# Pacing of the per-expert indirect gathers and scatters on the Pool DMA queue

A Trainium2 kernel in raw Bass, reviewed for correctness before it was run.

## The reference

~~~python
import numpy as np
import jax
import jax.numpy as jnp
def _softmax(x, axis=-1):
    return jax.nn.softmax(x, axis=axis)
def _gelu(x):
    return jax.nn.gelu(x, approximate=True)
def _silu(x):
    return jax.nn.silu(x)
def _sigmoid(x):
    return jax.nn.sigmoid(x)
def _layernorm(x, axis=-1, eps=1e-05):
    m = jnp.mean(x, axis=axis, keepdims=True)
    v = jnp.var(x, axis=axis, keepdims=True)
    return (x - m) / jnp.sqrt(v + eps)
def _scatter_add(tgt, idx, src, axis=0):
    return tgt.at[idx].add(src)
def _segment_sum(src, seg, n):
    return jax.ops.segment_sum(src, seg, n)
kernel_name = 'mk_prb_d1_jaxref_r8_05ca56'
def setup_inputs(seed: int=0):
    np.random.seed(seed)
    _w = jnp.asarray
    def _L0_attn_setup():
        import jax, jax.numpy as jnp
        import numpy as np
        EPS = 1e-06
        def _causal_depthwise_conv(x, conv_w, conv_b):
            B, L, d = x.shape
            lhs = jnp.transpose(x, (0, 2, 1))
            out = jax.lax.conv_general_dilated(lhs, conv_w, window_strides=(1,), padding=[(3, 0)], feature_group_count=d, dimension_numbers=('NCH', 'OIH', 'NCH'))
            out = out + conv_b[None, :, None]
            return jnp.transpose(out, (0, 2, 1))
        key = jax.random.key(seed)
        ks = jax.random.split(key, 8)
        B, L, d = (4, 512, 128)
        x = jax.random.normal(ks[0], (B, L, d), dtype=jnp.float32)
        conv_w = jax.random.normal(ks[1], (d, 1, 4), dtype=jnp.float32) * 0.02
        conv_b = jnp.zeros((d,), dtype=jnp.float32)
        lim = 1.0 / np.sqrt(d)
        W_r = jax.random.uniform(ks[2], (d, d), jnp.float32, -lim, lim)
        b_r = jax.random.uniform(ks[3], (d,), jnp.float32, -lim, lim)
        W_i = jax.random.uniform(ks[4], (d, d), jnp.float32, -lim, lim)
        b_i = jax.random.uniform(ks[5], (d,), jnp.float32, -lim, lim)
        log_a = jnp.full((d,), 7.5, dtype=jnp.float32)
        W_out = jax.random.uniform(ks[6], (d, d), jnp.float32, -lim, lim)
        gamma = jnp.ones((d,), dtype=jnp.float32)
        return {'x': x, 'conv_w': conv_w, 'conv_b': conv_b, 'W_r': W_r, 'b_r': b_r, 'W_i': W_i, 'b_i': b_i, 'log_a': log_a, 'W_out': W_out, 'gamma': gamma}
    _L0_attn_in = _L0_attn_setup()
    def _L0_ffn_setup():
        import math
        import jax, jax.numpy as jnp
        import numpy as np
        B, S, D, F, E = (8, 256, 128, 512, 8)
        CAPACITY_FACTOR = 1.0
        key = jax.random.key(seed)
        k1, k2, k3, k4 = jax.random.split(key, 4)
        x = jax.random.normal(k1, (B, S, D), dtype=jnp.float32)
        Wr = jax.random.normal(k2, (D, E), dtype=jnp.float32) * (1.0 / math.sqrt(D))
        W1 = jax.random.normal(k3, (E, D, F), dtype=jnp.float32) * (1.0 / math.sqrt(D))
        W2 = jax.random.normal(k4, (E, F, D), dtype=jnp.float32) * (1.0 / math.sqrt(F))
        return {'x': x, 'Wr': Wr, 'W1': W1, 'W2': W2}
    _L0_ffn_in = _L0_ffn_setup()
    _d = {'L0_attn_x': _L0_attn_in['x'], 'L0_attn_conv_w': _L0_attn_in['conv_w'], 'L0_attn_conv_b': _L0_attn_in['conv_b'], 'L0_attn_W_r': _L0_attn_in['W_r'], 'L0_attn_b_r': _L0_attn_in['b_r'], 'L0_attn_W_i': _L0_attn_in['W_i'], 'L0_attn_b_i': _L0_attn_in['b_i'], 'L0_attn_log_a': _L0_attn_in['log_a'], 'L0_attn_W_out': _L0_attn_in['W_out'], 'L0_attn_gamma': _L0_attn_in['gamma'], 'L0_ffn_Wr': _L0_ffn_in['Wr'], 'L0_ffn_W1': _L0_ffn_in['W1'], 'L0_ffn_W2': _L0_ffn_in['W2']}
    _x0 = _d['L0_attn_x']
    _d['L0_attn_x'] = jax.random.normal(jax.random.fold_in(jax.random.key(seed), 1), (16, 256, 128), dtype=_x0.dtype)
    del _x0
    return _d
def reference(L0_attn_x, L0_attn_conv_w, L0_attn_conv_b, L0_attn_W_r, L0_attn_b_r, L0_attn_W_i, L0_attn_b_i, L0_attn_log_a, L0_attn_W_out, L0_attn_gamma, L0_ffn_Wr, L0_ffn_W1, L0_ffn_W2):
    def _L0_attn_ref(x, conv_w, conv_b, W_r, b_r, W_i, b_i, log_a, W_out, gamma):
        import jax, jax.numpy as jnp
        import numpy as np
        EPS = 1e-06
        def _causal_depthwise_conv(x, conv_w, conv_b):
            B, L, d = x.shape
            lhs = jnp.transpose(x, (0, 2, 1))
            out = jax.lax.conv_general_dilated(lhs, conv_w, window_strides=(1,), padding=[(3, 0)], feature_group_count=d, dimension_numbers=('NCH', 'OIH', 'NCH'))
            out = out + conv_b[None, :, None]
            return jnp.transpose(out, (0, 2, 1))
        B, L, d = x.shape
        x_conv = _causal_depthwise_conv(x, conv_w, conv_b)
        r_t = jax.nn.sigmoid(x_conv @ W_r.T + b_r)
        i_t = jax.nn.sigmoid(x_conv @ W_i.T + b_i)
        a_base = jax.nn.sigmoid(log_a)
        a_t = a_base[None, None, :] ** (8.0 * r_t)
        inp = i_t * x_conv
        scale = jnp.sqrt(jnp.clip(1.0 - a_t * a_t, 0.0))
        def step(h, ab):
            a, b = ab
            h = a * h + b
            return (h, h)
        xs = (jnp.moveaxis(a_t, 1, 0), jnp.moveaxis(scale * inp, 1, 0))
        h0 = jnp.zeros((B, d), dtype=x.dtype)
        _, hs = jax.lax.scan(step, h0, xs)
        out = jnp.moveaxis(hs, 0, 1)
        out = out @ W_out.T
        rms = jax.lax.rsqrt(jnp.mean(out * out, axis=-1, keepdims=True) + EPS)
        return out * rms * gamma
    def _L0_ffn_ref(x, Wr, W1, W2):
        import math
        import jax, jax.numpy as jnp
        import numpy as np
        B, S, D, F, E = (8, 256, 128, 512, 8)
        CAPACITY_FACTOR = 1.0
        b, s, d = x.shape
        t = b * s
        cap = max(math.ceil(t * CAPACITY_FACTOR / E), 1)
        xf = x.reshape(t, d)
        probs = jax.nn.softmax(xf.astype(jnp.float32) @ Wr, axis=-1)
        eidx = jnp.argmax(probs, axis=-1)
        p_tok = jnp.take_along_axis(probs, eidx[:, None], axis=1)[:, 0]
        onehot = jax.nn.one_hot(eidx, E, dtype=jnp.int32)
        rank_all = jnp.cumsum(onehot, axis=0) - onehot
        rank = jnp.take_along_axis(rank_all, eidx[:, None], axis=1)[:, 0]
        keep = rank < cap
        slot = jnp.where(keep, rank, cap)
        dispatch = jnp.zeros((E, cap + 1), dtype=jnp.int32).at[eidx, slot].set(jnp.arange(t, dtype=jnp.int32))
        valid = jnp.zeros((E, cap + 1), dtype=bool).at[eidx, slot].set(keep)
        dispatch = dispatch[:, :cap]
        valid = valid[:, :cap]
        xe = xf[dispatch]
        h = jnp.maximum(jnp.einsum('ecd,edf->ecf', xe, W1), 0.0)
        ye = jnp.einsum('ecf,efd->ecd', h, W2)
        pe = p_tok[dispatch]
        ye = ye * (pe * valid.astype(ye.dtype))[:, :, None]
        y = jnp.zeros((t, d), dtype=x.dtype).at[dispatch.reshape(-1)].add(ye.reshape(E * cap, d).astype(x.dtype))
        return y.reshape(b, s, d)
    x = L0_attn_x
    xn = _layernorm(x, axis=-1)
    x = x + _L0_attn_ref(xn, L0_attn_conv_w, L0_attn_conv_b, L0_attn_W_r, L0_attn_b_r, L0_attn_W_i, L0_attn_b_i, L0_attn_log_a, L0_attn_W_out, L0_attn_gamma) + _L0_ffn_ref(xn, L0_ffn_Wr, L0_ffn_W1, L0_ffn_W2)
    return x
_drawn_inputs = setup_inputs
def setup_inputs(seed=0):
    import zlib
    import numpy as np
    out = dict(_drawn_inputs(seed))
    spreads = {'L0_attn_conv_b': (0.0, 0.1), 'L0_attn_log_a': (7.5, 0.2), 'L0_attn_gamma': (1.0, 0.2)}
    factors = {'L0_attn_W_r': 6.597, 'L0_attn_b_r': 8.0, 'L0_attn_b_i': 2.676}
    for name, (base, spread) in spreads.items():
        noise = np.random.default_rng([zlib.crc32(name.encode()), seed]).standard_normal(out[name].shape)
        drawn = base * np.exp(spread * noise) if base else spread * noise
        out[name] = jnp.asarray(drawn.astype(out[name].dtype))
    for name, factor in factors.items():
        out[name] = (out[name] * factor).astype(out[name].dtype)
    return out
~~~

## The kernel before

This version passed the check below.

Parts that the change does not touch are left out, as marked.

~~~python
from contextlib import ExitStack
import concourse.bass as bass
from concourse import mybir
F32 = mybir.dt.float32
I32 = mybir.dt.int32
F16 = mybir.dt.float16
F32R = mybir.dt.float32r
ALU = mybir.AluOpType
ACT = mybir.ActivationFunctionType
AX_X = mybir.AxisListType.X
P = 128
B, L, D = 16, 256, 128
T = B * L
E, F = 8, 512
CAP = T // E
C = 4
TC = T // C
SC = TC // L
NH = 8
HT = T // NH
NT = T // P
KF = F // P
WW = F + KF * D
ST = CAP // P
NS = E * ST
TAPS = 4
LN_EPS = 1e-5
RMS_EPS = 1e-6
LOGA_FLOOR = -20.0
ROUND = 1.5 * 2.0 ** 30
WR_T, WI_T, WO_T = 0, D, 2 * D
ROUTER = 3 * D
CONV_W = ROUTER + E
CONV_B, BIAS_R, BIAS_I, LOG_A = (CONV_W + TAPS + i for i in range(4))
NPAR = LOG_A + 1
def rglru_moe_kernel(nc, x, params, gamma, weights, xn_rows, y_rows, out):
# ... lines 37 to 44 left out
    with ExitStack() as ctx:
        def sb(name, shape, dt=F32):
            return ctx.enter_context(nc.sbuf_tensor(name, shape, dt))
        def psum(name):
            return ctx.enter_context(nc.psum_tensor(name, [P, 512], F32))
        def sem(name):
            return ctx.enter_context(nc.semaphore(name))
# ... lines 52 to 109 left out
        zeros = sca[:, 0:TC]
        gathered = xn_tok
        hs = xnT
        attn = sca
        ybuf = dec
        bank = [psum(f"bank{i}") for i in range(8)]
        tp = [bank[0], bank[1]]
        conv_bank = [bank[2], bank[3]]
        gate = [bank[4], bank[5]]
        hbank = [bank[0], bank[1], bank[2]]
        xg_bank = bank[3]
        tb = bank[6]
        logits = bank[6][:, 0:NT * E]
        table = bank[6][:, 0:NS]
        before = bank[7][:, 0:E * NT]
        totals = bank[7][:, E * NT:E * NT + E]
        obank = [bank[4], bank[5], bank[7]]
        def tile_of(e, s):
            if e == E - 1 and s >= 1:
                return hbank[s - 1][:, 0:D]
            return tb[:, s * D:(s + 1) * D]
        UNITS = ((0, 4), (4, 4), (8, 8), (16, 8), (24, 8))
        NU = len(UNITS)
        x_in = [sem(f"x_in{u}") for u in range(NU)]
        par_in = sem("par_in")
        gam_in = sem("gam_in")
        w_in = [sem(f"w_in{e}") for e in range(E)]
        zeroed = sem("zeroed")
        zero_out = sem("zero_out")
        xn_out = sem("xn_out")
        eps_done = sem("eps_done")
        ident_done = sem("ident_done")
        fill = sem("fill")
        consts = sem("consts")
        masks = sem("masks")
        valued = sem("valued")
        diag_done = sem("diag_done")
        coef = sem("coef")
        lna_act = sem("lna_act")
        stat_done = sem("stat_done")
        std_done = sem("std_done")
        rstd_done = sem("rstd_done")
        nmr_done = sem("nmr_done")
        norm_dve = sem("norm_dve")
        norm_act = sem("norm_act")
        norm_pool = sem("norm_pool")
        tp_done = sem("tp_done")
        xnT_act = sem("xnT_act")
        xnT_dve = sem("xnT_dve")
        logits_done = sem("logits_done")
        route = sem("route")
        onehot_done = sem("onehot_done")
        run_done = sem("run_done")
        before_done = sem("before_done")
        shift_done = sem("shift_done")
        exp_done = sem("exp_done")
        hi_done = sem("hi_done")
        low_done = sem("low_done")
        table_done = sem("table_done")
        dump_done = sem("dump_done")
        idx_done = sem("idx_done")
        prob_done = sem("prob_done")
        conv_mm = sem("conv_mm")
        conv_act = sem("conv_act")
        conv_dve = sem("conv_dve")
        gate_mm = sem("gate_mm")
        gate_free = sem("gate_free")
        decay_done = sem("decay_done")
        square_done = sem("square_done")
        clip_done = sem("clip_done")
        scale_done = sem("scale_done")
        gated_done = sem("gated_done")
        input_done = sem("input_done")
        scan_done = sem("scan_done")
        o_mm = sem("o_mm")
        ssq_done = sem("ssq_done")
        rms_std = sem("rms_std")
        rms_done = sem("rms_done")
        attn_done = sem("attn_done")
        sum_done = sem("sum_done")
        gather_in = [sem(f"gather_in{e}") for e in range(E)]
        w_hi_done = sem("w_hi_done")
        w_lo_done = sem("w_lo_done")
        xg_tp = sem("xg_tp")
        xg_done = sem("xg_done")
        xg_lo_done = sem("xg_lo_done")
        h_mm = sem("h_mm")
        h_done = sem("h_done")
        y_mm = sem("y_mm")
        y_done = sem("y_done")
        scattered = sem("scattered")
        y_in = [sem(f"y_in{n}") for n in range(NH)]
        weighed = sem("weighed")
        final_done = sem("final_done")
        stored = sem("stored")
        block = ctx.enter_context(nc.Block())
        POOL_TILES = (2, 3, 6, 7, 10, 11, 14, 15, 18, 19, 23, 26, 27, 31)
        ACT_TILES = (0, 1, 4, 5, 8, 9, 13, 16, 17, 22, 25)
        DVE_TILES = (12, 20, 21, 24, 28, 29, 30)
        DVE_HALVES = (7,)
        PE_CONV = 3
        def normalised(eng, n):
            for done, mine in ((norm_dve, DVE_TILES), (norm_act, ACT_TILES), (norm_pool, POOL_TILES)):
                count = sum(t < 4 * (n + 1) for t in mine)
                if count:
                    eng.wait_ge(done, count)
        def transposed(eng, n):
            if n in DVE_HALVES:
                eng.wait_ge(xnT_dve, sum(m <= n for m in DVE_HALVES))
            else:
                eng.wait_ge(xnT_act, n + 1 - sum(m <= n for m in DVE_HALVES))
        def convolved(eng, n):
            if n < PE_CONV:
                eng.wait_ge(conv_act, n + 1)
            else:
                eng.wait_ge(conv_dve, TAPS * (1 + (n - PE_CONV + 1) // 2))
        PE_AFTER_TABLE = "gates0"
        PE_AT = {5: "project0", 7: "project6 project7"}
        PE_AFTER = {0: "gates1", 1: "gates2", 2: "gates3", 5: "project1 project2", 6: "project3 project4 project5"}
        ACT_AT = {0: "decay0", 1: "decay1", 2: "decay2", 3: "decay3", 4: "scale1 scale2 scale3",
                  6: "squares1 squares2", 7: "squares3 squares4 squares5 squares6 squares7"}
        ACT_AFTER = {0: "gates1", 1: "gates2", 2: "gates3", 3: "scale0", 5: "squares0"}
        DVE_AT = {4: "recur0", 6: "rows0"}
        DVE_LATE = {0: "taps3", 1: "gated0 clip0", 2: "gated1 clip1", 3: "gated2 clip2 gated3 clip3",
                    4: "recur1", 5: "recur2 recur3", 6: "rows1 rows2", 7: "rows3 rows4 rows5 rows6 rows7"}
        DVE_AFTER = {}
        def stages(plan, e, names):
            for word in plan.get(e, "").split():
                stage = word.rstrip("0123456789")
                names[stage](int(word[len(stage):]))
        @block.sync
        def _(sp):
            for u, (t0, nt) in enumerate(UNITS):
                sp.dma_start(tiles(x_tok, t0, nt), tile_rows(x_rows, t0, nt)).then_inc(x_in[u], 16)
            for e in range(2):
                sp.dma_start(w_raw[:, e, :], weights[:, e * WW:(e + 1) * WW]).then_inc(w_in[e], 16)
            for u, (t0, nt) in enumerate(UNITS):
                normalised(sp, (t0 + nt) // 4 - 1)
                sp.dma_start(own_rows(xn_rows, t0, nt), tiles(xn_tok, t0, nt)).then_inc(xn_out, 16)
            sp.wait_ge(zeroed, 1)
            for c in range(C):
                sp.dma_start(y_rows[c * TC:(c + 1) * TC, :].rearrange("(p j) d -> p (j d)", p=P),
                             zeros).then_inc(zero_out, 16)
            for e in range(2, E):
                sp.dma_start(w_raw[:, e, :], weights[:, e * WW:(e + 1) * WW]).then_inc(w_in[e], 16)
            sp.wait_ge(scattered, 16 * NS)
            for n in range(NH):
                sp.dma_start(tiles(ybuf, 4 * n, 4), own_rows(y_rows, 4 * n, 4)).then_inc(y_in[n], 16)
            for n in range(0, NH, 2):
                sp.wait_ge(final_done, n + 1)
                sp.dma_start(tile_rows(out_rows, 4 * n, 4), tiles(ybuf, 4 * n, 4)).then_inc(stored, 16)
            sp.wait_ge(stored, 16 * NH)
        @block.gpsimd
        def _(pool):
            g = nc.gpsimd
            exact = dict(allow_small_or_imprecise_dtypes=True)
            g.memset(eps[:, 0:1], LN_EPS).then_inc(eps_done, 1)
            g.memset(eps[:, 1:2], RMS_EPS).then_inc(eps_done, 1)
            g.memset(eps[:, 2:3], 0.25).then_inc(eps_done, 1)
            g.memset(ident[:, :], 0.0).then_inc(fill, 1)
            g.memset(ones[:, :], 1.0).then_inc(fill, 1)
            g.memset(later[:, :], 0.0).then_inc(fill, 1)
            pool.wait_ge(fill, 1)
            g.affine_select(out=ident[:, :], in_=ident[:, :], compare_op=ALU.not_equal, fill=1.0, base=0,
                            pattern=[[-1, P]], channel_multiplier=1).then_inc(ident_done, 1)
            pool.wait_ge(fill, 3)
            g.affine_select(out=later[:, :], in_=later[:, :], compare_op=ALU.is_ge, fill=-1.0, base=0,
                            pattern=[[1, P]], channel_multiplier=-1).then_inc(consts, 1)
            g.iota(tok_id[:, :], [[1, NT]], base=-T // 2, channel_multiplier=NT, **exact).then_inc(consts, 1)
            g.iota(block_id[:, :, :], [[P, ST], [0, NT]], base=0, channel_multiplier=0, **exact).then_inc(consts, 1)
            g.iota(slot_in[:, :], [[P, ST]], base=0, channel_multiplier=1, **exact).then_inc(consts, 1)
            g.iota(spare[:, :, :], [[CAP, E], [P, ST]], base=T // 2, channel_multiplier=1,
                   **exact).then_inc(consts, 1)
            def normalise(u):
                t0, nt = UNITS[u]
                pool.wait_ge(nmr_done, u + 1)
                for t in range(t0, t0 + nt):
                    if t in POOL_TILES:
                        g.tensor_scalar(xn_tok[:, t * D:(t + 1) * D], x_tok[:, t * D:(t + 1) * D], rstd[:, t:t + 1],
                                        nmr[:, t:t + 1], ALU.mult, ALU.add).then_inc(norm_pool, 1)
            def number(part):
                v0, v1 = part * P // 4, (part + 1) * P // 4
                g.iota(values[:, v0:v1, :], [[1, P // 4], [0, NT]], base=v0, channel_multiplier=0,
                       **exact).then_inc(valued, 1)
            number(0)
            normalise(0)
            number(1)
            normalise(1)
            pool.wait_ge(par_in, 16)
            pool.wait_ge(ident_done, 1)
            for k in range(TAPS):
                g.tensor_scalar(diag[:, k, :], ident[:, :], par[:, CONV_W + k:CONV_W + k + 1], 0.0, ALU.mult,
                                ALU.add).then_inc(diag_done, 1)
            normalise(2)
            normalise(3)
            normalise(4)
            number(2)
            number(3)
            def gather(e):
                for s in range(e * ST, (e + 1) * ST):
                    g.indirect_dma_start(gathered[:, s * D:(s + 1) * D], None, xn_rows,
                                         bass.IndirectOffsetOnAxis(ap=idx_in[:, s:s + 1], axis=0)
                                         ).then_inc(gather_in[e], 16)
            def scatter(e):
                for s in range(e * ST, (e + 1) * ST):
                    pool.wait_ge(y_done, s + 1 if e == E - 1 else ST * (e + 1))
                    g.indirect_dma_start(y_rows, bass.IndirectOffsetOnAxis(ap=idx_out[:, s:s + 1], axis=0),
                                         gathered[:, s * D:(s + 1) * D], None).then_inc(scattered, 16)
            pool.wait_ge(xn_out, 16 * NU)
            pool.wait_ge(tp_done, NH)
            pool.wait_ge(idx_done, 1)
            AHEAD = 4
            for e in range(AHEAD):
                gather(e)
            pool.wait_ge(idx_done, 2)
            pool.wait_ge(zero_out, 16 * C)
            for e in range(E):
                scatter(e)
                if e + AHEAD < E:
                    gather(e + AHEAD)
        @block.tensor
        def _(pe):
            mm = nc.tensor.matmul
            pe.wait_ge(ident_done, 1)
            for _ in range(24):
                mm(bank[7][:, 0:P], ident[:, :], ident[:, :], start=True, stop=True)
            def router(n):
                if n == 0:
                    pe.wait_ge(par_in, 16)
                transposed(pe, n)
                for t in range(4 * n, 4 * n + 4):
                    last = mm(logits[:, t * E:(t + 1) * E], xnT[:, t * P:(t + 1) * P],
                              par[:, ROUTER:ROUTER + E], start=True, stop=True)
                last.then_inc(logits_done, 1)
            for n in range(NH):
                normalised(pe, n)
                if n >= 2:
                    transposed(pe, n - 2)
                for i in range(4):
                    t = 4 * n + i
                    last = nc.tensor.transpose(tp[n % 2][:, i * P:(i + 1) * P],
                                               xn_tok[:, t * D:(t + 1) * D], ident[:, :])
                last.then_inc(tp_done, 1)
                if n >= 1:
                    router(n - 1)
            router(NH - 1)
            def conv(n, first, last_tap):
                if n == 0 and first == 0:
                    pe.wait_ge(diag_done, TAPS)
                elif n >= 2 and first == 0:
                    pe.wait_ge(conv_act, n - 1)
                cols = slice(n * HT, (n + 1) * HT)
                bnk = conv_bank[n % 2][:, :]
                src = xnT[:, cols].rearrange("d (s l) -> d s l", l=L)
                dst = bnk.rearrange("d (s l) -> d s l", l=L)
                for back in range(first, last_tap):
                    if back == 0:
                        ins = mm(bnk, diag[:, TAPS - 1, :], xnT[:, cols], start=True, stop=False)
                    else:
                        ins = mm(dst[:, :, back:], diag[:, TAPS - 1 - back, :], src[:, :, 0:L - back],
                                 start=False, stop=(back == TAPS - 1))
                if last_tap == TAPS:
                    ins.then_inc(conv_mm, 1)
            def gate_half(c, i):
                n = 4 * c + i
                convolved(pe, 2 * c + i % 2)
                if n >= 2:
                    pe.wait_ge(gate_free, n - 1)
                w = WR_T if i < 2 else WI_T
                mm(gate[n % 2][:, :], par[:, w:w + D], xc[:, c * TC + (i % 2) * HT:c * TC + (i % 2 + 1) * HT],
                   start=True, stop=True).then_inc(gate_mm, 1)
            def gates(c):
                for i in range(4):
                    gate_half(c, i)
            conv(0, 0, 2)
            pe.wait_ge(masks, 3)
            pe.wait_ge(consts, 5)
            mm(before, ones[:, :], offset[:, :], start=True, stop=False)
            pe.wait_ge(onehot_done, 1)
            mm(before, later[:, :], onehot[:, :, :].rearrange("p e t -> p (e t)"), start=False, stop=False)
            pe.wait_ge(run_done, 1)
            mm(before, ones[:, :], run[:, :, :].rearrange("p e t -> p (e t)"), start=False,
               stop=True).then_inc(before_done, 1)
            mm(totals, ones[:, :], run[:, :, NT - 1], start=True, stop=True).then_inc(before_done, 1)
            conv(0, 2, TAPS)
            conv(1, 0, 2)
            pe.wait_ge(shift_done, 1)
            pe.wait_ge(hi_done, 1)
            for t in range(NT):
                if t % (NT // 4) == 0:
                    pe.wait_ge(low_done, t // (NT // 4) + 1)
                last = mm(table, low_eq[:, :, t], hi_val[:, :, :, t].rearrange("p e s -> p (e s)"),
                          start=(t == 0), stop=(t == NT - 1))
            last.then_inc(table_done, 1)
            conv(1, 2, TAPS)
            conv(2, 0, TAPS)
            def turn(e):
                pe.wait_ge(gather_in[e], 16 * ST)
                if e == 0:
                    pe.wait_ge(conv_act, PE_CONV)
                else:
                    pe.wait_ge(xg_lo_done, e)
                for i in range(ST):
                    s = e * ST + i
                    last = nc.tensor.transpose(xg_bank[:, i * P:(i + 1) * P],
                                               gathered[:, s * D:(s + 1) * D], ident[:, :])
                last.then_inc(xg_tp, 1)
            def up(e):
                pe.wait_ge(xg_lo_done, e + 1)
                pe.wait_ge(w_lo_done, e + 1)
                for k in range(KF):
                    n = e * KF + k
                    if n >= 3:
                        pe.wait_ge(h_done, n - 2)
                    b = hbank[n % 3][:, :]
                    w = slice(k * P, (k + 1) * P)
                    mm(b, w_hi[:, e % 2, w], xg_hi[:, :], start=True, stop=False)
                    mm(b, w_hi[:, e % 2, w], xg_lo[:, :], start=False, stop=False)
                    mm(b, w_lo[:, e % 2, w], xg_hi[:, :], start=False, stop=True).then_inc(h_mm, 1)
            def down(e):
                if e == 0:
                    pe.wait_ge(idx_done, 2)
                else:
                    pe.wait_ge(y_done, ST * e)
                for s in range(ST):
                    for k in range(KF):
                        if s == 0:
                            pe.wait_ge(h_done, KF * e + k + 1)
                        last = mm(tile_of(e, s), h_sb[:, k * CAP + s * P:k * CAP + (s + 1) * P],
                                  w_raw[:, e, F + k * D:F + (k + 1) * D], start=(k == 0), stop=(k == KF - 1))
                    if s == ST - 1 or e == E - 1:
                        last.then_inc(y_mm, 1)
            def project(n):
                pe.wait_ge(scan_done, n // 2 + 1)
                if n >= 3:
                    pe.wait_ge(attn_done, 4 * (n - 2))
                else:
                    pe.wait_ge(gate_free, 4 * C)
                    pe.wait_ge(dump_done, 1)
                for i in range(4):
                    t = 4 * n + i
                    last = mm(obank[n % 3][:, i * D:(i + 1) * D], hs[:, t * P:(t + 1) * P],
                              par[:, WO_T:WO_T + D], start=True, stop=True)
                last.then_inc(o_mm, 1)
            names = {"gates": gates, "project": project}
            stages({0: PE_AFTER_TABLE}, 0, names)
            turn(0)
            up(0)
            for e in range(E):
                if e + 1 < E:
                    turn(e + 1)
                down(e)
                stages(PE_AT, e, names)
                if e + 1 < E:
                    up(e + 1)
                stages(PE_AFTER, e, names)
        @block.scalar
        def _(act):
            a = nc.scalar.activation
            act.dma_start(par[:, :], params).then_inc(par_in, 16)
            act.dma_start(gam[:, :], gamma.partition_broadcast(P)).then_inc(gam_in, 16)
            nc.scalar.preload_act_table_set("sqrt_and_others")
            def root(u):
                t0, nt = UNITS[u]
                if u == 0:
                    act.wait_ge(eps_done, 3)
                act.wait_ge(stat_done, (t0 + nt) // 2)
                a(std[:, t0:t0 + nt], stats[:, t0:t0 + nt, 2], ACT.Sqrt, bias=eps[:, 0:1],
                  scale=1.0 / D).then_inc(std_done, 1)
            def normalise(u):
                t0, nt = UNITS[u]
                act.wait_ge(nmr_done, u + 1)
                for t in range(t0, t0 + nt):
                    if t in ACT_TILES:
                        a(xn_tok[:, t * D:(t + 1) * D], x_tok[:, t * D:(t + 1) * D], ACT.Identity,
                          scale=rstd[:, t:t + 1], bias=nmr[:, t:t + 1]).then_inc(norm_act, 1)
            def untile(n):
                act.wait_ge(tp_done, n + 1)
                a(xnT[:, n * HT:(n + 1) * HT], tp[n % 2][:, :], ACT.Copy).then_inc(xnT_act, 1)
            root(0)
            root(1)
            normalise(0)
            normalise(1)
            untile(0)
            root(2)
            untile(1)
            normalise(2)
            root(3)
            untile(2)
            normalise(3)
            root(4)
            untile(3)
            normalise(4)
            untile(4)
            untile(5)
            untile(6)
            nc.scalar.preload_act_table_set("natural_log_exp_and_others")
            act.wait_ge(coef, 1)
            a(lna[:, 1:2], lna[:, 0:1], ACT.Exp, scale=-1.0).then_inc(lna_act, 1)
            act.wait_ge(shift_done, 1)
            a(shifted[:, :, :], shifted[:, :, :], ACT.Exp).then_inc(exp_done, 1)
            def biased(n):
                act.wait_ge(conv_mm, n + 1)
                a(xc[:, n * HT:(n + 1) * HT], conv_bank[n % 2][:, :], ACT.Identity,
                  bias=par[:, CONV_B:CONV_B + 1]).then_inc(conv_act, 1)
            def gates(c):
                if c == 0:
# ... lines 517 to 819 left out
def kernel(**inputs):
# ... lines 821 to 837 left out
    args = [nc.dram_tensor(n, v.shape, mybir.dt.from_np(v.dtype), kind="ExternalInput").ap()
            for n, v in arrays.items()]
    xn_rows = nc.dram_tensor("xn_rows", (T, D), F32, kind="Internal").ap()
    y_rows = nc.dram_tensor("y_rows", (2 * T, D), F32, kind="Internal").ap()
    out = nc.dram_tensor("out_0", (B, L, D), F32, kind="ExternalOutput").ap()
# ... lines 843 to 846 left out
~~~

## The change

The change bounds how many indirect DMAs the Pool engine has outstanding while it moves expert tiles in and out. Before each gather after the first two, Pool waits until the completion count says that the gather two places earlier has landed. Each scatter does the same on `scattered`. The existing completion semaphores are reused, so that descriptor pressure falls without any change to what the other engines wait for.

~~~diff
--- before.py
+++ after.py
@@ -306,14 +306,20 @@
             number(2)
             number(3)
             def gather(e):
                 for s in range(e * ST, (e + 1) * ST):
+                    if s % ST >= 2:
+                        pool.wait_ge(gather_in[e], 16 * (s % ST - 1))
+                    elif s >= 2:
+                        pool.wait_ge(gather_in[e - 1], 16 * (ST - 1 + s % ST))
                     g.indirect_dma_start(gathered[:, s * D:(s + 1) * D], None, xn_rows,
                                          bass.IndirectOffsetOnAxis(ap=idx_in[:, s:s + 1], axis=0)
                                          ).then_inc(gather_in[e], 16)
             def scatter(e):
                 for s in range(e * ST, (e + 1) * ST):
                     pool.wait_ge(y_done, s + 1 if e == E - 1 else ST * (e + 1))
+                    if s >= 2:
+                        pool.wait_ge(scattered, 16 * (s - 1))
                     g.indirect_dma_start(y_rows, bass.IndirectOffsetOnAxis(ap=idx_out[:, s:s + 1], axis=0),
                                          gathered[:, s * D:(s + 1) * D], None).then_inc(scattered, 16)
             pool.wait_ge(xn_out, 16 * NU)
             pool.wait_ge(tp_done, NH)
~~~

## The check

The check is the build for the chip, then a run in the instruction-level simulator with its race detector on. The run must end, and the outputs must be finite and agree with the reference within bounds. The ways it can end:

A. it passes
B. a data race: two accesses to the same memory (SBUF, PSUM or DRAM) that nothing orders, a PSUM bank conflict among them
C. a semaphore race: a wait that different increments can meet, or an increment or clear that is not ordered with a wait and can change what the wait sees
D. deadlock or hang: instructions wait on each other for ever, whether the build finds the cycle, the simulator stops, or the run times out
E. NaN or inf turns up in an output or on the way
F. wrong values: finite, but they differ from the reference by more than the check allows
G. a read of memory that was never written or still holds another tile's data, or an access out of bounds
H. the build refuses the kernel: no space, an operand or instruction that the hardware rules do not allow, or a check of the builder such as low-precision accumulation
I. the chip stops the program with an error

## The review, before the run

The sizes are T = 4096, E = 8, CAP = 512, ST = 4 and NS = 32. Only Pool's instruction stream changes. No address, shape, dtype or arithmetic is touched.

**Deadlock.** `gather(0)` issues s = 0 and 1 freely, then waits for 16 at s = 2 and 32 at s = 3. `gather(e)` for e ≥ 1 waits on `gather_in[e - 1]` for 48 and 64, then on its own semaphore for 16 and 32. Every threshold counts DMAs that Pool has already issued, and those DMAs depend on no later instruction. In `scatter`, s waits for 16·(s−1), and s scatters are already issued by then. The `y_done` waits are unchanged. PE needs `gather_in[e]` at 64, and all four gathers of e are still issued in the same order. `gather(4)` follows `scatter(0)` as before. No cycle was found.

**Final counts.** Each `gather_in[e]` still ends at 64, for `pe.wait_ge(gather_in[e], 16 * ST)`. `scattered` still ends at 512, for `sp.wait_ge(scattered, 16 * NS)`. Both wait for the whole total, so completion order does not matter to them.

**Data hazards.** `gathered` aliases `xn_tok`. The waits on `xn_out`, `tp_done` and `idx_done` still precede the first gather. Scatters still follow `y_done`, and `zero_out` still precedes them. Extra waits only delay Pool, so no buffer is reused earlier than before. No PSUM bank is involved.

**Intermediate waits on a shared DMA semaphore.** This place deserves the least trust. In `gather(0)` at s = 2, Pool runs `pool.wait_ge(gather_in[e], 16 * (s % ST - 1))`, a wait for 16. The DMAs for s = 0 and s = 1 are both in flight, both carry `.then_inc(gather_in[e], 16)`, and nothing orders their completions.

The value 16 can therefore come from s = 0, from s = 1, or from engine increments of both mixed together. The Trainium skill's DMA page (DMA: Bandwidth & Descriptors) describes this case. Two in-flight DMAs sharing a semaphore can pass an intermediate threshold before the earlier one has landed, and one queue does not order completions. It advises one semaphore per in-flight slot.

The pattern repeats:
- At s % 4 = 3 the wait is for 32 while the second and third DMAs may be outstanding.
- At s % 4 = 0 with e ≥ 1 the wait is for 48 while the last two gathers of e−1 may be outstanding.
- Only s % 4 = 1 with e ≥ 1 waits for the full 64, which is unambiguous.
- `pool.wait_ge(scattered, 16 * (s - 1))` has at least two candidates, s−2 and s−1, for every s from 2 to 31.

The surrounding waits do not close this. `y_done` orders a scatter's source data, not the completion of an earlier scatter. PE's wait for 64 comes on another engine and does not order Pool's wait for 16.

The visible part of the earlier kernel avoids such waits. `x_in[u]`, `w_in[e]` and `y_in[n]` are separate semaphores even for DMAs issued from one queue. `xn_out`, `zero_out`, `gather_in[e]` and `scattered` are awaited only at their totals.

No data depends on the new thresholds, so the output would probably still be right. The detector, however, judges the ordering of increments against waits. Passing would require it to treat one Pool queue's completions as FIFO.

**Values, NaN, bounds, build.** The same indices, tiles and instruction kinds are used, and the waits are plain `wait_ge`. For s % ST ≥ 2 the index is e. Otherwise `s >= 2` implies e ≥ 1, so `gather_in[e - 1]` never wraps to −1. No new storage or semaphore is allocated.

Chances: A 23%, B 3%, C 68%, D 3%, E 0.5%, F 0.5%, G 0.5%, H 1%, I 0.5%.

Forecast: C

## The result

The version failed with a semaphore race.

~~~text
SemaphoreRace: Pool (I-166) waits for semaphore $168 gather_in0 >= 16, which can be met by Pool (I-160) (incremented it to 16) and also by Pool (I-163) (incremented it to 32): on hardware the wait may pass after either.
~~~

## The repair

A later version passed the same check. Against the failing version:

~~~diff
--- before.py
+++ after.py
@@ -301,43 +301,39 @@
                 g.tensor_scalar(diag[:, k, :], ident[:, :], par[:, CONV_W + k:CONV_W + k + 1], 0.0, ALU.mult,
                                 ALU.add).then_inc(diag_done, 1)
             normalise(2)
             normalise(3)
             normalise(4)
             number(2)
             number(3)
             def gather(e):
                 for s in range(e * ST, (e + 1) * ST):
-                    if s % ST >= 2:
-                        pool.wait_ge(gather_in[e], 16 * (s % ST - 1))
-                    elif s >= 2:
-                        pool.wait_ge(gather_in[e - 1], 16 * (ST - 1 + s % ST))
                     g.indirect_dma_start(gathered[:, s * D:(s + 1) * D], None, xn_rows,
                                          bass.IndirectOffsetOnAxis(ap=idx_in[:, s:s + 1], axis=0)
                                          ).then_inc(gather_in[e], 16)
             def scatter(e):
                 for s in range(e * ST, (e + 1) * ST):
                     pool.wait_ge(y_done, s + 1 if e == E - 1 else ST * (e + 1))
-                    if s >= 2:
-                        pool.wait_ge(scattered, 16 * (s - 1))
                     g.indirect_dma_start(y_rows, bass.IndirectOffsetOnAxis(ap=idx_out[:, s:s + 1], axis=0),
                                          gathered[:, s * D:(s + 1) * D], None).then_inc(scattered, 16)
             pool.wait_ge(xn_out, 16 * NU)
             pool.wait_ge(tp_done, NH)
             pool.wait_ge(idx_done, 1)
             AHEAD = 4
             for e in range(AHEAD):
                 gather(e)
             pool.wait_ge(idx_done, 2)
             pool.wait_ge(zero_out, 16 * C)
             for e in range(E):
+                pool.wait_ge(gather_in[min(e + AHEAD, E) - 1], 16 * ST)
                 scatter(e)
                 if e + AHEAD < E:
+                    pool.wait_ge(scattered, 16 * ST * (e + 1))
                     gather(e + AHEAD)
         @block.tensor
         def _(pe):
             mm = nc.tensor.matmul
             pe.wait_ge(ident_done, 1)
             for _ in range(24):
                 mm(bank[7][:, 0:P], ident[:, :], ident[:, :], start=True, stop=True)
             def router(n):
                 if n == 0:
~~~

## Which parts matter

Each of these was run through the same check:

- only the part of the repair at lines 310 to 313 (from `if s % ST >= 2:`) of the failing version: failed with a semaphore race ("SemaphoreRace: Pool (I-219) waits for semaphore $185 scattered >= 16, which can be met by Pool (I-211) (incremented it to 16) and also by Pool (I-215) (incremented it to 32): on hardware the wait may pass after either.")
- only the part of the repair at lines 320 to 321 (from `if s >= 2:`) of the failing version: failed with a semaphore race, as before
- only the part of the repair at lines 333 to 335 (from `scatter(e)`) of the failing version: failed with a semaphore race, as before
- the repair without its part at lines 310 to 313 (from `if s % ST >= 2:`) of the failing version: failed with a semaphore race, as before
- the repair without its part at lines 320 to 321 (from `if s >= 2:`) of the failing version: failed with a semaphore race ("SemaphoreRace: Pool (I-220) waits for semaphore $185 scattered >= 16, which can be met by Pool (I-212) (incremented it to 16) and also by Pool (I-216) (incremented it to 32): on hardware the wait may pass after either.")
- the repair without its part at lines 333 to 335 (from `scatter(e)`) of the failing version: passed the check

## Why

**The fault.** The change added three kinds of wait to Pool's stream in two blocks, and both blocks race independently.

In `gather(0)`, trips s = 0 and s = 1 match neither branch, so both indirect DMAs go out with no wait between them. Both carry `.then_inc(gather_in[e], 16)` on the same semaphore. At s = 2, `pool.wait_ge(gather_in[e], 16 * (s % ST - 1))` evaluates to a wait for 16·(2 − 1) = 16.

This is Pool's only wait on `gather_in[0]` for 16, so it is the one the tool names. The two increments it lists, to 16 and to 32, are those of s = 0 and s = 1. Nothing orders the two completions, so 16 can be met by either DMA. The wait is meant to say that the gather two places back has landed, and it cannot say that.

The scatter block repeats the mistake. Scatters s = 0 and s = 1 both add 16 to `scattered`. At s = 2, `pool.wait_ge(scattered, 16 * (s - 1))` waits for 16 while both may be outstanding. Between the two scatters stands only a `y_done` wait. It orders the source data, not the completion of the first scatter.

**What the repair does.** It has three parts, and the runs separate them.

- Deleting only the gather waits moves the report to `scattered >= 16`, with increments to 16 and to 32.
- Deleting only the scatter waits leaves the report as before.
- The whole repair without the gather deletion fails as before, and without the scatter deletion it fails on `scattered`. Both deletions are therefore needed.
- The whole repair without its new waits near `scatter(e)` passed. Those waits are not part of the cure. Added alone, they left the race as before.

The two deletions cure the fault. They remove the ambiguous waits, and no buffer depended on them. PE still waits for `16 * ST` on each `gather_in[e]`, and SP still waits for `16 * NS` on `scattered`. With only the deletions, Pool's stream is that of the passing kernel.

**The new waits.** They pace by whole batches. `gather_in[...] >= 16 * ST` asks for 64, the full total of the four gathers on that semaphore. `scattered >= 16 * ST * (e + 1)` runs for e = 0 to 3, when exactly 4·(e + 1) scatters have been issued and the next ones come after the wait. Each threshold needs every increment issued so far on its semaphore, so only one state can meet it.

They do not restore the pacing two DMAs deep. Up to 16 gathers go out before the first of these waits.

**Not settled.** The tool reported one race per run, so the gather waits for 32 and 48 were never reported by themselves. By the same count they are ambiguous too. Keeping the two-deep bound with a separate semaphore for each in-flight slot was not run. No run shows whether the pacing helps speed or descriptor pressure.

## On a chip

The ambiguity is real on a chip: the Trainium skill's page "DMA: Bandwidth & Descriptors" says that two in-flight DMAs on one semaphore can fill an intermediate count before the earlier one has landed, and that one queue does not order completions. In this code the harm would be a looser bound on outstanding DMAs rather than wrong data, because every shown consumer of the gathered or scattered rows waits for the full total. That rests on the code and the skill page; no chip run is shown.

## The review in hindsight

The forecast was right, and it named the very wait the tool reported. The deciding step took the first trip that waits and counted what was in flight: at s = 2 the threshold is 16, and "The DMAs for s = 0 and s = 1 are both in flight". It then asked whether anything orders the completions and rejected the shared queue, PE's wait for 64 and, for the scatters, `y_done`.

It also listed `scattered` as a second site of the same fault, which the part runs confirmed. Keeping the question of data apart from the question of the wait was sound, since a consumer that waits for the total makes the output safe but does not make the intermediate wait unambiguous.

One detail is loose. For s % 4 = 3 it calls only the second and third DMAs possibly outstanding, but since the wait for 16 does not prove that the first has landed, the first may be outstanding as well. This does not change the verdict.

## What to carry to other kernels

When a change adds a wait on a DMA semaphore, count the DMAs already issued on that semaphore at that point. Check that the threshold needs all of their increments, and count as well any DMAs that another engine may have issued on that semaphore; if a subset can meet it and nothing orders their completions, it does not say which DMA has landed, even when all were issued from one queue. To pace DMAs, wait for a whole batch before issuing more on its semaphore, as the repair does, or give each in-flight slot its own semaphore, as the Trainium skill's page "DMA: Bandwidth & Descriptors" advises. After finding one such wait, look for its twins: here the gather and the scatter waits each failed without the other.
